# A change to a kernel

A Trainium2 kernel in raw Bass. Each change is traced through the code before it is run; then its result is given, and at the end why.

## The inputs

From the reference program:

~~~python
kernel_name = 'mk_flamingo_gated_d1_seqx_r4_173a1c'
~~~

The reference program's inputs, by name, type and shape:

~~~text
x: float32 [2, 1024, 256]
ctx_1024: float32 [2, 154, 256]
mask_BxS2_bf1: bool [2, 154]
g_xattn: float32 [1]
g_ffn: float32 [1]
L0_xattn_Wq: float32 [256, 256]
L0_xattn_bq: float32 [256]
L0_xattn_Wk: float32 [256, 256]
L0_xattn_bk: float32 [256]
L0_xattn_Wv: float32 [256, 256]
L0_xattn_bv: float32 [256]
L0_xattn_Wo: float32 [256, 256]
L0_xattn_bo: float32 [256]
L0_ffn_Wg: float32 [256, 8]
L0_ffn_W1: float32 [8, 256, 1024]
L0_ffn_b1: float32 [8, 1024]
L0_ffn_W2: float32 [8, 1024, 256]
L0_ffn_b2: float32 [8, 256]
~~~

## The kernel

This version passes the check below. Parts that the changes do not touch are left out, as marked.

~~~python
from contextlib import ExitStack
import concourse.bass as bass
import numpy as np
from concourse import mybir
P = 128
F32, F16, I32, U8 = mybir.dt.float32, mybir.dt.float16, mybir.dt.int32, mybir.dt.uint8
ALU = mybir.AluOpType
ACT = mybir.ActivationFunctionType
AX_X = mybir.AxisListType.X
N_HEADS = 16
TOP_K = 2
EPS = 1e-5
# ... lines 13 to 15 left out
def build(nc, x, ctx, mask, g_xattn, g_ffn, wq, bq, wk, bk, wv, bv, wo, bo, wg, w1, b1, w2, b2, out):
    B, L, D = x.shape
    S = ctx.shape[1]
    E = wg.shape[1]
    F = w1.shape[2]
    N = B * L
    T = N // P
    HD = D // N_HEADS
    VC = 32
    B2_ROWS = 33
    KC = D // P
    NPAIR = N_HEADS // 2
    UT = TILES_PER_UNIT * P
    U = N // UT
    UNITS_PER_BATCH = L // UT
    S2 = S - P
    SP = P + 32
    FC = F // P
    NT = (N * TOP_K + E * (P - 1)) // P
    TAB = (NT + 7) // 8 * 8
    W_CHUNK = 1024
    W_SCALE = 64.0
# ... lines 38 to 41 left out
    ROW_ONE = 96
# ... lines 43 to 46 left out
    x_t = x.rearrange("b l d -> (b l) d").rearrange("(t p) d -> p t d", p=P)
# ... lines 48 to 51 left out
    with es:
        def sb(name, shape, dt=F32):
            return es.enter_context(nc.sbuf_tensor(name, shape, dt))
        def sem(name):
            return es.enter_context(nc.semaphore(name))
# ... lines 57 to 59 left out
        bias_q, bias_o = sb("bias_q", [P, KC]), sb("bias_o", [P, D])
        gates, tanh_g = sb("gates", [P, 2]), sb("tanh_g", [P, 2])
        wg_sb = sb("wg_sb", [P, KC, E])
        b2x, b2_rows = sb("b2x", [B2_ROWS, E, D * 2], U8), sb("b2_rows", [B2_ROWS, P], F16)
        ident, pad_mask = sb("ident", [P, P]), sb("pad_mask", [P, 1])
# ... lines 65 to 68 left out
        W_stage = [sb(f"W_stage{i}", [P, W_CHUNK]) for i in range(2)]
        with ExitStack() as es_setup:
            outer, es = es, es_setup
            X_early = sb("X_early", [P, 4, D])
            b2_stage = sb("b2_stage", [B2_ROWS, E * D])
            sb("W2_early_place", [P, 27136 - 12288 - 1024], U8)
            ctx_a, ctx_b = sb("ctx_a", [P, B, D]), sb("ctx_b", [S2, B, D])
            W_nat = sb("W_nat", [P, 4, KC, D])
            WT_kv = sb("WT_kv", [P, 2, KC, D])
            ctxT = sb("ctxT", [P, KC, B, SP])
            ctxT_late = sb("ctxT_late", [P, KC, B, 4, SP - P])
            b1_nat = sb("b1_nat", [E * FC, P])
            bias_k, bias_v, bias_v_pad = sb("bias_k", [P, KC]), sb("bias_v", [P, D]), sb("bias_v_pad", [P, D])
            stats1 = sb("stats1", [P, T, 6])
            var1, newton1, half_bits1 = sb("var1", [P, T]), sb("newton1", [P, T]), sb("half_bits1", [P, T], I32)
            mask_u8, mask_f = sb("mask_u8", [P, B * S], U8), sb("mask_f", [P, B * S])
            mask_h = sb("mask_h", [P, B * S], F16)
            kf = sb("kf", [P, B, KC, S])
            kh, kl = sb("kh", [P, B, KC, S], F16), sb("kl", [P, B, KC, S], F16)
            v_a = [sb("v_a0", [P, N_HEADS, VC])]
            v_b = [sb("v_b0", [P, 4, 4, VC])]
# ... lines 90 to 92 left out
        with ExitStack() as es_attn:
            outer, es = es, es_attn
            WT_qo = sb("WT_qo", [P, 2, KC, D])
            kst = sb("kst", [P, B, NPAIR, 2, SP], F16)
# ... lines 97 to 100 left out
            qst = [sb(f"qst{i}", [P, NPAIR, UT], F16) for i in range(3)]
# ... lines 102 to 116 left out
        with ExitStack() as es_route:
            outer, es = es, es_route
            before = sb("before", [P, P], F16)
# ... lines 120 to 127 left out
            chosen16 = sb("chosen16", [P, T * E], F16)
# ... lines 129 to 142 left out
        xh, xl = ([sb(f"{n}{i}", [P, KC * P], F16) for i in range(3)] for n in ("xh", "xl"))
        h32 = [sb(f"h32_{i}", [P, FC // 2 * P]) for i in range(4)]
        hh, hl = ([sb(f"{n}{i}", [P, FC // 2 * P], F16) for i in range(4)] for n in ("hh", "hl"))
        y_sb = [sb(f"y_sb{i}", [P, D]) for i in range(3)]
        bank = [es.enter_context(nc.psum_tensor(f"bank{i}", [P, 512], F32)) for i in range(8)]
        XT_BANKS, Y_BANKS, H_BANKS = bank[4:6], bank[6:8], bank[0:4]
# ... lines 149 to 155 stand in the diff
        ctx_turned, ctxT0_made, ctxT1_made = sem("ctx_turned"), sem("ctxT0_made"), sem("ctxT1_made")
        w_turned, wT_made, b1_turned, b1_made = sem("w_turned"), sem("wT_made"), sem("b1_turned"), sem("b1_made")
        kv_filled, kv_made, mask_made = sem("kv_filled"), sem("kv_made"), sem("mask_made")
        kst_sp_landed, kst_pool_landed = sem("kst_sp_landed"), sem("kst_pool_landed")
        v_made, ctx_late_made, kst_late_made = sem("v_made"), sem("ctx_late_made"), sem("kst_late_made")
        bo_gated = sem("bo_gated")
        dve_step = sem("dve_step")
        ln1_done, x_biased = sem("ln1_done"), sem("x_biased")
        pv_evac = sem("pv_evac")
        a_filled, a_evac, q_filled, q_high, q_free = sem("a_filled"), sem("a_evac"), sem("q_filled"), sem("q_high"), sem("q_free")
        qst_landed = [sem(f"qst_landed{i}") for i in range(3)]
        max_landed = [sem(f"max_landed{i}") for i in range(3)]
        s1_filled, rowmax_done, negmax_done = sem("s1_filled"), sem("rowmax_done"), sem("negmax_done")
        s2_filled, exp_done, pv_done = sem("s2_filled"), sem("exp_done"), sem("pv_done")
        x2_done, ln2_done = sem("x2_done"), sem("ln2_done")
        xn2_stored = sem("xn2_stored")
        consts2_made = sem("consts2_made")
        w_staged, w_used, w_ready = [sem("w_staged0"), sem("w_staged1")], sem("w_used"), sem("w_ready")
        w_high = sem("w_high")
        exp_z_made, chosen_made, ranked = sem("exp_z_made"), sem("chosen_made"), sem("ranked")
        at_place_made, tab_filled, tables_made = sem("at_place_made"), sem("tab_filled"), sem("tables_made")
        b2_zeroed, b2_loaded, b2_high, b2_made, x2_stored = sem("b2_zeroed"), sem("b2_loaded"), sem("b2_high"), sem("b2_made"), sem("x2_stored")
        gathered = [sem(f"gathered{i}") for i in range(3)]
        xt_filled, xh_made, xl_made = sem("xt_filled"), sem("xh_made"), sem("xl_made")
        h_filled, gelu_done, hh_made, hl_made = sem("h_filled"), sem("gelu_done"), sem("hh_made"), sem("hl_made")
        h_used, y_made, scattered = sem("h_used"), sem("y_made"), sem("scattered")
        def x_unit(u):
            return X_early[:, 2 * u:2 * u + 2, :] if u < 2 else X_late[:, 2 * u - 4:2 * u - 2, :]
        ITEMS = NPAIR + 2
        FRAMES = range(U + 2)
        def live(u):
            return 0 <= u < U
        A_USES = [("xT", 0), ("xT", 1), ("maxT", 0), ("xT", 2)]
        A_USES += [(k, u + d) for u in FRAMES for k, d in (("xn2T", -2), ("outT", -1), ("attnT", -1), ("maxT", 1), ("xT", 3)) if live(u + d)]
        Q_USES = [("q", 0), ("q", 1), ("q", 2)]
        Q_USES += [(k, u + d) for u in FRAMES for k, d in (("logits", -2), ("outT", -1), ("wo", -1), ("q", 3)) if live(u + d)]
# ... lines 192 to 198 stand in the diff
                  for e in range(E) for k in range(KC)]
        chunks += [(w2[e, k * P:(k + 4) * P, :].rearrange("(c p) d -> p c d", p=P),
                    *(W2[:, v, e, k * D * 2:(k + 4) * D * 2].bitcast(F16) for v in range(2)))
                   for e in range(E) for k in range(0, FC, 4)]
        SETUP_CHUNKS = 4
# ... lines 204 to 210 stand in the diff
            for r in rs:
# ... lines 212 to 219 stand in the diff
        def send_query_low(engine, v):
            for r in range(4):
                engine.dma_start(qst[v % 3][32:64, r:NPAIR:4, :],
                                 ql[32 * r:32 * r + 32, :, :]).then_inc(qst_landed[v % 3], 16)
        block = es.enter_context(nc.Block())
        @block.sync
# ... lines 226 to 242 stand in the diff
                    sp.dma_start(qst[v % 3][ROW_MAX:ROWS, :, j * P:(j + 1) * P],
                                 negmaxT[16 * j:16 * j + 16, :].unsqueeze(1).broadcast_to([16, NPAIR, P])
                                 ).then_inc(max_landed[v % 3], 16)
            def send_query(v):
                sp.wait_ge(q_high, v + 1)
                if v >= 3:
                    sp.wait_ge(s2_filled, ITEMS * (v - 2))
                send_query_high(sp, v)
                sp.wait_ge(q_free, q_nth["q", v])
                send_query_low(sp, v)
# ... lines 253 to 255 left out
            for u in FRAMES:
                if live(u + 1):
                    send_maxima(u + 1)
                if live(u - 1):
                    v = u - 1
                    sp.wait_ge(ln2_done, v + 1)
                    sp.dma_start(xn2_t[:, 2 * v:2 * v + 2, :], xn2[:, :, :]).then_inc(xn2_stored, 16)
                    sp.dma_start(out_t[:, 2 * v:2 * v + 2, :], x_unit(v)).then_inc(x2_stored, 16)
                    if v == 0:
                        sp.dma_start(out[N:N + P, :], X_early[:, 0, :]).then_inc(x2_stored, 16)
                if live(u + 3):
                    send_query(u + 3)
            sp.wait_ge(x2_stored, 16 * (U + 1))
        @block.gpsimd
        def _(pool):
            nc.gpsimd.memset(ident[:, :], 0.0).then_inc(ident_zeroed, 1)
            nc.gpsimd.memset(pad_mask[:, :], 1.0).then_inc(ident_zeroed, 1)
            pool.wait_ge(ident_zeroed, 2)
            nc.gpsimd.affine_select(out=ident[:, :], in_=ident[:, :], compare_op=ALU.not_equal, fill=1.0, base=0,
                                    pattern=[[-1, P]], channel_multiplier=1).then_inc(consts_made, 1)
            for j in range(4):
                pool.wait_ge(consts_made, j + 1)
                part = pad_mask[32 * j:32 * j + 32, :]
# ... lines 279 to 281 left out
            for b in range(B):
                nc.gpsimd.memset(kst[:, b, :, :, :], 0.0).then_inc(kst_zeroed, 1)
            pool.wait_ge(kst_zeroed, B)
            for b in range(B):
                sel = kst[ROW_ONE:ROW_ONE + 32, b, :, :, 0:S].rearrange("p n a s -> p (n a) s")
                nc.gpsimd.affine_select(out=sel, in_=sel, compare_op=ALU.not_equal, fill=1.0, base=-1,
                                        pattern=[[-1, N_HEADS], [0, S]], channel_multiplier=1).then_inc(select_made, 1)
            def load(n):
                src = chunks[n][0]
                dst = W_stage[n % 2][:, :]
# ... lines 292 to 313 stand in the diff
            pool.wait_ge(q_free, len(Q_USES))
            pool.wait_ge(xn2_stored, 16 * U)
            nc.gpsimd.memset(ones[:, :], 1.0).then_inc(consts2_made, 1)
            nc.gpsimd.memset(before[:, :], 1.0).then_inc(consts2_made, 1)
            nc.gpsimd.memset(lower[:, :, :], 1.0).then_inc(consts2_made, 1)
# ... lines 319 to 343 left out
            pool.wait_ge(x2_stored, 16 * (U + 1))
            for t in range(NT):
                if t + 5 < NT:
# ... lines 347 to 373 stand in the diff
                    act.wait_ge(q_filled, q_nth["outT", v - 1])
                nc.scalar.activation(outT[:, n, :], PV_BANKS[n][:, :], ACT.Copy).then_inc(pv_evac, 1)
            def evacuate_x(v):
# ... lines 377 to 379 left out
                nc.scalar.activation(xnT[:, :, :].rearrange("p c t -> p (c t)"), A_BANK[:, :], ACT.Copy).then_inc(a_evac, 1)
            def query_high(v):
# ... lines 382 to 384 left out
                for c in range(KC):
                    ins = nc.scalar.activation(qh[:, c, :], Q_BANK[:, c * UT:(c + 1) * UT], ACT.Identity, bias=bias_q[:, c:c + 1])
                ins.then_inc(q_high, 1)
            def evacuate_maxima(v):
                act.wait_ge(a_filled, a_nth["maxT", v])
                if v >= 1:
                    act.wait_ge(max_landed[(v - 1) % 3], MAX_PER_USE * ((v - 1) // 3 + 1))
# ... lines 392 to 430 stand in the diff
                        g = ITEMS * u + i
                        act.wait_ge(s2_filled, g + 1)
                        if g >= 3:
# ... lines 434 to 439 stand in the diff
                        v = u - 2
                        act.wait_ge(a_filled, a_nth["xn2T", v])
                        act.wait_ge(q_filled, q_nth["wo", v])
                        nc.scalar.activation(xn2T[:, :, :, :].rearrange("p j c t -> p (j c t)"), A_BANK[:, :], ACT.Copy).then_inc(a_evac, 1)
                    if i == 4 and live(u - 1):
# ... lines 445 to 448 left out
                        nc.scalar.activation(attnT[:, :, :, :].rearrange("p j c t -> p (j c t)"), A_BANK[:, :], ACT.Copy).then_inc(a_evac, 1)
# ... lines 450 to 457 left out
                    if i in W_SLOTS[u]:
                        weights_high(SETUP_CHUNKS + w_steps.index((u, i)))
            act.wait_ge(q_free, len(Q_USES))
            act.wait_ge(xn2_stored, 16 * U)
            nc.scalar.activation(exp_z[:, :, :], Z[:, :, :], ACT.Exp, scale=-1.0).then_inc(exp_z_made, 1)
            def to_high(t):
# ... lines 464 to 466 left out
                nc.scalar.activation(xh[t % 3][:, :], XT_BANKS[t % 2][:, 0:KC * P], ACT.Copy).then_inc(xh_made, 1)
# ... lines 468 to 470 left out
            def gelu(s):
# ... lines 472 to 480 left out
                for m in range(FC // 2):
                    ins = nc.scalar.activation(h32[s % 4][:, m * P:(m + 1) * P], H_BANKS[s % 4][:, m * P:(m + 1) * P],
                                               ACT.Gelu_apprx_tanh, scale=1.0 / W_SCALE, bias=biases[m])
# ... lines 484 to 494 left out
        def _(dve):
            steps = [0]
            def step(ins):
# ... lines 498 to 512 stand in the diff
                step(ins)
                for j in range(2 * len(src)):
                    ins = nc.vector.bn_aggr(mv[:, j, :], stats[:, j, :])
                step(ins)
                step(nc.vector.tensor_scalar(var[:, :], mv[:, :, 1], EPS, None, ALU.add))
                step(nc.vector.tensor_scalar(half_bits[:, :], var[:, :].bitcast(I32), 1, None, ALU.logical_shift_right))
                nc.vector.tensor_scalar(var[:, :], var[:, :], -0.5, None, ALU.mult)
                step(nc.vector.tensor_scalar(rstd[:, :].bitcast(I32), half_bits[:, :], -1, RSQRT_MAGIC, ALU.mult, ALU.add))
            def refine_rstd(times, var, rstd, newton):
                for _ in range(times):
                    step(nc.vector.tensor_tensor(newton[:, :], rstd[:, :], rstd[:, :], ALU.mult))
                    step(nc.vector.tensor_tensor(newton[:, :], newton[:, :], var[:, :], ALU.mult))
                    step(nc.vector.scalar_tensor_tensor(out=rstd[:, :], in0=newton[:, :], scalar=1.5, in1=rstd[:, :], op0=ALU.add, op1=ALU.mult))
            def normalise(dst, src, mv, rstd):
                for j in range(2):
                    ins = nc.vector.tensor_scalar(dst[:, j, :], src[:, j, :], mv[:, j, 0:1], rstd[:, j:j + 1], ALU.subtract, ALU.mult)
                return ins
            def layernorm1(v):
                if v >= 1:
                    dve.wait_ge(q_filled, q_nth["q", v - 1])
                normalise(xn, x_unit(v), mv1[:, 2 * v:2 * v + 2, :], rstd1[:, 2 * v:2 * v + 2]).then_inc(ln1_done, 1)
# ... lines 534 to 538 left out
            def first_norm(units):
                for u in units:
                    dve.wait_ge(x_loaded[u], 16)
                tiles = slice(2 * units[0], 2 * units[-1] + 2)
                row_moments([x_unit(u) for u in units], stats1[:, tiles, :], mv1[:, tiles, :], var1[:, tiles], rstd1[:, tiles], half_bits1[:, tiles])
                refine_rstd(3, var1[:, tiles], rstd1[:, tiles], newton1[:, tiles])
            def query_low(v):
                dve.wait_ge(q_high, v + 1)
                if v >= 1:
                    dve.wait_ge(qst_landed[(v - 1) % 3], QST_PER_USE * ((v - 1) // 3 + 1))
                for c in range(KC):
                    ins = nc.vector.scalar_tensor_tensor(out=ql[:, c, :], in0=Q_BANK[:, c * UT:(c + 1) * UT], scalar=bias_q[:, c:c + 1],
                                                         in1=qh[:, c, :], op0=ALU.add, op1=ALU.subtract)
                ins.then_inc(q_free, 1)
            def reduce_maxima(v, n):
                g = 2 * NPAIR * v + n
                dve.wait_ge(s1_filled, g + 1)
                nc.vector.reduce_max(rowmax[:, 2 * n:2 * n + 2],
                                     S1_BANKS[g % 2][:, 0:2 * S].rearrange("p (a s) -> p a s", a=2),
                                     AX_X).then_inc(rowmax_done, 1)
            def negate_maxima(v):
                dve.wait_ge(rowmax_done, 2 * NPAIR * (v + 1))
                if v >= 1:
                    dve.wait_ge(a_filled, a_nth["maxT", v - 1])
                nc.vector.tensor_scalar(negmax[:, :], rowmax[:, :], -1.0, None, ALU.mult).then_inc(negmax_done, 1)
            def weights_low(n):
                if n == E * KC:
                    dve.wait_ge(kst_late_made, 1)
                if n == len(chunks) - 4:
                    dve.wait_ge(pv_done, ITEMS * UNITS_PER_BATCH)
                dve.wait_ge(w_high, n + 1)
# ... lines 570 to 581 stand in the diff
                                                    scalar=bias_k[:, c:c + 1], in1=mask_f[:, :].rearrange("p (b s) -> p b s", b=B),
                                                    op0=ALU.add, op1=ALU.mult))
                nc.vector.tensor_copy(kh[:, :, c, :], kf[:, :, c, :]).then_inc(kv_made, 1)
                dve.wait_ge(kv_made, 2 * c + 1)
                nc.vector.tensor_tensor(kl[:, :, c, :], kf[:, :, c, :], kh[:, :, c, :], ALU.subtract).then_inc(kv_made, 1)
            row = slice(ROW_ONE, ROW_ONE + 1)
            nc.vector.tensor_scalar(mask_h[row, :], mask_f[row, :], -MASK_ADDEND, MASK_ADDEND, ALU.mult, ALU.add).then_inc(mask_row_made, 1)
            dve.wait_ge(ctxT0_made, 1)
            dve.wait_ge(ctxT1_made, 1)
            nc.vector.tensor_copy(ctxT_late[:, :, :, :, :].rearrange("p k b j s -> p (k b) j s"),
# ... lines 592 to 609 stand in the diff
                                              bias_v[:, :].rearrange("p (h d) -> p h d", h=N_HEADS), ALU.add)
            ins.then_inc(v_made, 1)
            dve.wait_ge(kv_filled, 4)
            for b in range(B):
                for j in range(4):
                    rows = slice(32 * j, 32 * j + 32)
                    ins = nc.vector.scalar_tensor_tensor(
                        out=v_b[b][rows, :, j, 0:HD],
                        in0=V_BANKS[1][rows, b * D:(b + 1) * D].rearrange("p (q j d) -> p q j d", q=4, j=4)[:, :, j, :],
                        scalar=pad_mask[rows, 0:1],
# ... lines 620 to 650 stand in the diff
                        nc.vector.memset(b2_rows[0:1, :], 1.0)
                        nc.vector.memset(b2_rows[last, :], 1.0)
                        dve.wait_ge(b2_high, 1)
                        nc.vector.scalar_tensor_tensor(out=b2_low, in0=b2_stage[last, :], scalar=W_SCALE, in1=b2_low,
                                                       op0=ALU.mult, op1=ALU.subtract).then_inc(b2_made, 1)
# ... lines 656 to 659 left out
                    if i == 3 and live(u + 1):
                        negate_maxima(u + 1)
# ... lines 662 to 669 left out
                    if i == 4 and live(u + 3):
                        layernorm1(u + 3)
                    if i == 5 and live(u - 1):
                        v = u - 1
                        dve.wait_ge(q_filled, q_nth["wo", v])
                        dve.wait_ge(x_biased, v + 1)
                        unit = x_unit(v).rearrange("p j d -> p (j d)")
                        nc.vector.scalar_tensor_tensor(out=unit, in0=Q_BANK[:, :], scalar=tanh_g[:, 0:1], in1=unit,
                                                       op0=ALU.mult, op1=ALU.add).then_inc(q_free, 1)
                        dve.wait_ge(q_free, q_nth["wo", v])
# ... lines 680 to 682 left out
                    if i == 7 and live(u - 1):
# ... lines 684 to 686 left out
                        normalise(xn2, x_unit(v), mv, rstd).then_inc(ln2_done, 1)
# ... lines 688 to 704 left out
            nc.vector.tensor_scalar(chosen16[:, :], rank[:, :], float(TOP_K), None, ALU.is_lt).then_inc(chosen_made, 1)
# ... lines 706 to 730 left out
            for n in range(0, M, PLACES):
                nc.vector.tensor_tensor(at_place[:, n:n + PLACES, :], place_f[:, n:n + PLACES].unsqueeze(2).broadcast_to([P, PLACES, P]),
                                        iota_slot[:, :].unsqueeze(1).broadcast_to([P, PLACES, P]), ALU.is_equal).then_inc(at_place_made, 1)
# ... lines 734 to 742 left out
            nc.vector.scalar_tensor_tensor(out=scatter_tab[:, :], in0=empty[:, :], scalar=spare_row[:, 0:1], in1=token_m1[:, :],
                                           op0=ALU.mult, op1=ALU.add).then_inc(tables_made, 1)
            def to_low(t):
                dve.wait_ge(xh_made, t + 1)
                nc.vector.tensor_tensor(xl[t % 3][:, :], XT_BANKS[t % 2][:, 0:KC * P], xh[t % 3][:, :], ALU.subtract).then_inc(xl_made, 1)
            def split_h(s):
# ... lines 749 to 753 left out
                nc.vector.tensor_tensor(hl[s % 4][:, :], h32[s % 4][:, :], hh[s % 4][:, :], ALU.subtract).then_inc(hl_made, 1)
            def weigh_y(t):
# ... lines 756 to 758 left out
                nc.vector.tensor_scalar(y_sb[t % 3][:, :], Y_BANKS[t % 2][:, 0:D], gate_tab[:, t:t + 1], None, ALU.mult).then_inc(y_made, 1)
# ... lines 760 to 769 left out
        def _(pe):
            pe.wait_ge(consts_made, 1)
            pe.wait_ge(ctx_loaded, 32)
            for b in range(B):
# ... lines 774 to 776 left out
                ins.then_inc(ctx_turned, 1)
# ... lines 778 to 782 left out
            pe.wait_ge(wk_loaded, 16)
            turn_weights(1, bank[2])
            pe.wait_ge(wq_loaded, 16)
            turn_weights(0, bank[3])
            pe.wait_ge(ctxT0_made, 1)
            pe.wait_ge(ctxT1_made, 1)
# ... lines 789 to 802 left out
            def softmax_v(g):
# ... lines 804 to 811 left out
                for a in range(2):
                    rhs = probs[:, g % 3, a, :]
                    if kind == "pair":
                        q, j = divmod(2 * n + a, 4)
                        dst, lhs = PV_BANKS[q // 2][VC * j:VC * (j + 1), q % 2 * UT:(q % 2 + 1) * UT], v_a[b][:, 2 * n + a, :]
                    else:
                        dst, lhs = PV_BANKS[n][:, a * UT:(a + 1) * UT], v_b[b][:, 2 * n + a, :, :].rearrange("p j c -> p (j c)")
                    ins = nc.tensor.matmul(dst, lhs, rhs, start=(i % 5 == 0 and a == 0), stop=(i % 5 == 4), skip_group_check=True)
                ins.then_inc(pv_done, 1)
            def max_scores(v, n):
                b = v // UNITS_PER_BATCH
                g = 2 * NPAIR * v + n
                j, p = divmod(n, NPAIR)
# ... lines 825 to 832 stand in the diff
                    pe.wait_ge(rowmax_done, g - 1)
                nc.tensor.matmul(S1_BANKS[g % 2][:, 0:2 * S].rearrange("p (a s) -> p a s", a=2), qst[v % 3][0:ROW_MAX, p, j * P:(j + 1) * P],
                                 kst[0:ROW_MAX, b, p, :, 0:S], start=True, stop=True).then_inc(s1_filled, 1)
            def turn_values(j, dst):
                for q in range(4):
                    ins = nc.tensor.transpose(dst[:, q * P:(q + 1) * P], outT[:, q // 2, q % 2 * UT + j * P:q % 2 * UT + (j + 1) * P], ident[:, :])
                return ins
            def turn_x(v):
                a_use("xT", v)
                pe.wait_ge(ln1_done, v + 1)
                for c in range(KC):
                    for j in range(2):
                        ins = nc.tensor.transpose(A_BANK[:, c * UT + j * P:c * UT + (j + 1) * P], xn[:, j, c * P:(c + 1) * P], ident[:, :])
# ... lines 846 to 853 left out
            def turn_maxima(v):
                a_use("maxT", v)
                pe.wait_ge(negmax_done, v + 1)
                nc.tensor.transpose(A_BANK[0:2 * N_HEADS, 0:P], negmax[:, :], ident[:, :]).then_inc(a_filled, 1)
# ... lines 858 to 860 left out
            pe.wait_ge(wv_loaded, 16)
            turn_weights(2, bank[0])
            pe.wait_ge(wo_loaded, 16)
# ... lines 864 to 870 stand in the diff
            ins.then_inc(kv_filled, 1)
            pe.wait_ge(ctx_late_made, 1)
            for b in range(B):
                for k in range(KC):
# ... lines 875 to 885 stand in the diff
                max_scores(1, n)
            for u in FRAMES:
                for i in range(ITEMS):
                    if i == 0 and live(u - 1):
                        softmax_v(ITEMS * u - 1)
                    if live(u):
# ... lines 892 to 903 left out
                        if kind == "pair":
                            for a in range(2):
                                ins = nc.tensor.matmul(dst[:, a * UT:(a + 1) * UT], kst[0:ROWS, b, n, a, 0:P], qst[u % 3][0:ROWS, n, :],
# ... lines 907 to 1005 left out
            def layer1(t, m, weights):
# ... lines 1007 to 1018 left out
                if m % (FC // 2) == FC // 2 - 1:
                    ins.then_inc(h_filled, 1)
            def layer2(t, m, both, row):
                s = 2 * t + m // (FC // 2)
                if m == 0 and t >= 2:
                    pe.wait_ge(y_made, t - 1)
                if m % (FC // 2) == 0:
# ... lines 1026 to 1030 left out
                nc.tensor.matmul(y, hh[s % 4][:, cut], both[0], start=False, stop=False)
                nc.tensor.matmul(y, hh[s % 4][:, cut], both[1], start=False, stop=False)
                ins = nc.tensor.matmul(y, hl[s % 4][:, cut], both[0], start=False, stop=(m == FC - 1))
                if m % (FC // 2) == FC // 2 - 1:
                    ins.then_inc(h_used, 1)
            turn(0)
            pe.wait_ge(b2_made, 1)
            pe.wait_ge(w_ready, len(chunks))
            pe.wait_ge(tables_made, 1)
            load_experts(0)
            expert = {}
            for s in range(2 * NT + LEAD):
                if s % 2 == 0 and s < 2 * NT:
                    expert[s // 2] = pe.snap(pe_expert[s // 2], min_val=0, max_val=E - 1)
                for m in range(FC // 2 * (s % 2), FC // 2 * (s % 2 + 1)):
                    t, m2 = s // 2, (m + FC // 2) % FC
# ... lines 1047 to 1060 left out
_INS = ["x", "ctx_1024", "mask_BxS2_bf1", "g_xattn", "g_ffn", "L0_xattn_Wq", "L0_xattn_bq", "L0_xattn_Wk", "L0_xattn_bk",
        "L0_xattn_Wv", "L0_xattn_bv", "L0_xattn_Wo", "L0_xattn_bo", "L0_ffn_Wg", "L0_ffn_W1", "L0_ffn_b1", "L0_ffn_W2", "L0_ffn_b2"]
def kernel(**inputs):
# ... lines 1064 to 1075 left out
    B, L, D = inputs["x"].shape
# ... lines 1077 to 1080 left out
~~~

## The check

Each version is built for the chip and then run in the instruction-level simulator with its race detector on. The run must end, and the outputs must be finite and agree with the reference within bounds. A version can fail by a data race, a semaphore race, a deadlock, NaN or inf, wrong values, a read of memory that it has not written, or a refusal by the build. The simulator fills memory that was never written with NaN and refuses most reads of bytes that still belong to an earlier tile.

## Change 1, to the kernel above

~~~diff
--- before.py
+++ after.py
@@ -149,7 +149,7 @@
         K_BANKS, V_BANKS = bank[6:8], (bank[3], bank[2])
         S2_BANKS, PV_BANKS, A_BANK, Q_BANK, S1_BANKS = bank[0:2], bank[2:4], bank[4], bank[5], bank[6:8]
         x_loaded = [sem(f"x_loaded{u}") for u in range(U)]
-        ctx_loaded, bias_loaded = sem("ctx_loaded"), sem("bias_loaded")
+        ctx_loaded, mask_loaded, kq_bias_loaded, bias_loaded = (sem(n) for n in ("ctx_loaded", "mask_loaded", "kq_bias_loaded", "bias_loaded"))
         wk_loaded, wq_loaded, wv_loaded, wo_loaded = (sem(f"{n}_loaded") for n in ("wk", "wq", "wv", "wo"))
         kst_zeroed, ident_zeroed, consts_made, select_made = sem("kst_zeroed"), sem("ident_zeroed"), sem("consts_made"), sem("select_made")
         mask_row_made, mask_row_landed, tanh_made = sem("mask_row_made"), sem("mask_row_landed"), sem("tanh_made")
@@ -192,7 +192,7 @@
         a_nth = {use: n + 1 for n, use in enumerate(A_USES)}
         q_nth = {use: n + 1 for n, use in enumerate(Q_USES)}
         QST_PER_USE, MAX_PER_USE = 12 * 16, 2 * 16
-        KST_LANDED = 16 * 12
+        KST_SP, KST_POOL = 16 * 8, 16 * 16
         def item_heads(i):
             return ("pair", i - 1 - i // 5) if i % 5 else ("late", i // 5)
         chunks = [(w1[e, k * P:(k + 1) * P, :], *(W1[:, v, e, k * F * 2:(k + 1) * F * 2].bitcast(F16) for v in range(2)))
@@ -204,7 +204,7 @@
         W_SLOTS = {u: ((0, 3, 7), (0, 3, 6, 8))[u % 2] if u < U else () for u in FRAMES}
         w_steps = [(u, i) for u in FRAMES for i in W_SLOTS[u]]
         assert len(w_steps) == len(chunks) - SETUP_CHUNKS
-        bias_at = {0: 0, **{SETUP_CHUNKS + w_steps.index((u - 1, W_SLOTS[u - 1][0])): u for u in range(1, U)}}
+        bias_at = {SETUP_CHUNKS: 0, **{SETUP_CHUNKS + w_steps.index((u - 1, W_SLOTS[u - 1][0])): u for u in range(1, U)}}
         def max_items(u, i):
             return [(u + 1, NPAIR + 2 * i + k) for k in range(2)] if i < 4 else [(u + 2, 2 * (i - 6) + k) for k in range(2)] if i >= 6 else []
         def stack_keys(engine, grp, src, rs, landed):
@@ -212,8 +212,8 @@
                 row = 32 * grp + 16 * (r % 2)
                 engine.dma_start(kst[row:row + 16, :, r // 2:NPAIR:4, r % 2, 0:S],
                                  src[16 * r:16 * r + 16, :, :, :].rearrange("p b c s -> p (b c) s")).then_inc(landed, 16)
-        def send_query_high(engine, v):
-            for grp in (0, 2):
+        def send_query_high(engine, v, groups=(0, 2)):
+            for grp in groups:
                 for r in range(4):
                     engine.dma_start(qst[v % 3][32 * grp:32 * grp + 32, r:NPAIR:4, :],
                                      qh[32 * r:32 * r + 32, :, :]).then_inc(qst_landed[v % 3], 16)
@@ -226,17 +226,23 @@
         def _(sp):
             sp.dma_start(ctx_a[:, :, :], ctx[:, 0:P, :].rearrange("b s d -> s b d")).then_inc(ctx_loaded, 16)
             sp.dma_start(ctx_b[:, :, :], ctx[:, P:S, :].rearrange("b s d -> s b d")).then_inc(ctx_loaded, 16)
-            for n, w, loaded in ((1, wk, wk_loaded), (0, wq, wq_loaded)):
+            sp.dma_start(x_unit(0), x_t[:, 0:2, :]).then_inc(x_loaded[0], 16)
+            for n, w, loaded in ((0, wq, wq_loaded), (2, wv, wv_loaded), (3, wo, wo_loaded)):
                 sp.dma_start(W_nat[:, n, :, :], w.rearrange("(c p) d -> p c d", p=P)).then_inc(loaded, 16)
-            sp.dma_start(x_unit(0), x_t[:, 0:2, :]).then_inc(x_loaded[0], 16)
-            for n, w, loaded in ((2, wv, wv_loaded), (3, wo, wo_loaded)):
-                sp.dma_start(W_nat[:, n, :, :], w.rearrange("(c p) d -> p c d", p=P)).then_inc(loaded, 16)
-            for u in range(1, U):
+            for u in range(1, 4):
                 sp.dma_start(x_unit(u), x_t[:, 2 * u:2 * u + 2, :]).then_inc(x_loaded[u], 16)
             sp.wait_ge(kst_zeroed, 2)
             sp.wait_ge(kv_made, 2 * KC - 1)
             stack_keys(sp, 0, kh, range(8), kst_sp_landed)
-            stack_keys(sp, 1, kh, range(4), kst_sp_landed)
+            sp.wait_ge(select_made, 2)
+            sp.wait_ge(mask_row_made, 1)
+            for b in range(B):
+                sp.dma_start(kst[ROW_ONE:ROW_ONE + 1, b, :, :, 0:S].rearrange("p n a s -> p (n a) s"),
+                             mask_h[ROW_ONE:ROW_ONE + 1, b * S:(b + 1) * S].unsqueeze(1).broadcast_to([1, N_HEADS, S])).then_inc(mask_row_landed, 16)
+            sp.wait_ge(q_high, 1)
+            send_query_high(sp, 0, (2,))
+            for u in range(4, U):
+                sp.dma_start(x_unit(u), x_t[:, 2 * u:2 * u + 2, :]).then_inc(x_loaded[u], 16)
             def send_maxima(v):
                 sp.wait_ge(a_evac, a_nth["maxT", v])
                 for j in range(2):
@@ -292,22 +298,27 @@
                 if len(src.shape) == 3:
                     dst = dst.rearrange("p (c d) -> p c d", c=4)
                 pool.dma_start(dst, src).then_inc(w_staged[n % 2], 16)
+            pool.wait_ge(x_loaded[0], 16)
             load(0)
-            load(1)
             pool.wait_ge(kst_zeroed, 2)
+            pool.wait_ge(kv_made, 2 * KC - 1)
+            stack_keys(pool, 1, kh, range(8), kst_pool_landed)
             pool.wait_ge(kv_made, 2 * KC)
             stack_keys(pool, 2, kl, range(8), kst_pool_landed)
-            stack_keys(pool, 1, kh, range(4, 8), kst_pool_landed)
+            load(1)
             pool.wait_ge(select_made, B)
             nc.gpsimd.memset(b2_stage[:, :], 0.0).then_inc(b2_zeroed, 1)
             pool.wait_ge(b2_zeroed, 1)
-            pool.wait_ge(bo_gated, 1)
-            for n in range(len(chunks)):
+            for n, (_, high, low) in enumerate(chunks):
                 if n in bias_at:
                     u = bias_at[n]
+                    pool.wait_ge(bo_gated, 1)
                     pool.wait_ge(ln1_done, u + 1)
                     nc.gpsimd.tensor_tensor(x_unit(u), x_unit(u),
                                             bias_o[:, :].unsqueeze(1).broadcast_to([P, 2, D]), ALU.add).then_inc(x_biased, 1)
+                if n < SETUP_CHUNKS:
+                    pool.wait_ge(w_high, n + 1)
+                    nc.gpsimd.tensor_tensor(low, W_stage[n % 2][:, :], high, ALU.subtract).then_inc(w_ready, 1)
                 if n + 2 < len(chunks):
                     pool.wait_ge(w_ready, n + 1)
                     load(n + 2)
@@ -347,27 +358,23 @@
                     gather(t + 5)
                 scatter(t)
             pool.wait_ge(scattered, 16 * NT)
-        BIAS_DMAS = 9
+        BIAS_DMAS = 6
         @block.scalar
         def _(act):
+            act.dma_start(W_nat[:, 1, :, :], wk.rearrange("(c p) d -> p c d", p=P)).then_inc(wk_loaded, 16)
+            act.dma_start(mask_u8[:, :], mask.rearrange("b s -> (b s)").partition_broadcast(P)).then_inc(mask_loaded, 16)
             with nc.allow_non_contiguous_dma(reason="bias columns"):
-                act.dma_start(bias_q[:, :], bq.rearrange("(c p) -> p c", p=P)).then_inc(bias_loaded, 16)
-                act.dma_start(bias_k[:, :], bk.rearrange("(c p) -> p c", p=P)).then_inc(bias_loaded, 16)
-            act.dma_start(bias_v[:, :], bv.partition_broadcast(P)).then_inc(bias_loaded, 16)
-            act.dma_start(bias_o[:, :], bo.partition_broadcast(P)).then_inc(bias_loaded, 16)
-            act.dma_start(gates[:, 0:1], g_xattn.partition_broadcast(P)).then_inc(bias_loaded, 16)
-            act.dma_start(gates[:, 1:2], g_ffn.partition_broadcast(P)).then_inc(bias_loaded, 16)
-            act.dma_start(mask_u8[:, :], mask.rearrange("b s -> (b s)").partition_broadcast(P)).then_inc(bias_loaded, 16)
-            act.dma_start(wg_sb[:, :, :], wg.rearrange("(c p) e -> p c e", p=P)).then_inc(bias_loaded, 16)
-            act.dma_start(b1_nat[:, :], b1.rearrange("e (m p) -> (e m) p", p=P)).then_inc(bias_loaded, 16)
-            act.wait_ge(bias_loaded, 16 * BIAS_DMAS)
-            nc.scalar.activation(tanh_g[:, :], gates[:, :], ACT.Tanh).then_inc(tanh_made, 1)
+                act.dma_start(bias_k[:, :], bk.rearrange("(c p) -> p c", p=P)).then_inc(kq_bias_loaded, 16)
+                act.dma_start(bias_q[:, :], bq.rearrange("(c p) -> p c", p=P)).then_inc(kq_bias_loaded, 16)
             def weights_high(n):
                 if n == E * KC:
                     act.wait_ge(x2_stored, 16 * 3)
                     act.wait_ge(b2_made, 1)
                 act.wait_ge(w_staged[n % 2], 16 * (n // 2 + 1))
-                nc.scalar.activation(chunks[n][1], W_stage[n % 2][:, :], ACT.Copy, scale=W_SCALE).then_inc(w_high, 1)
+                ins = nc.scalar.activation(chunks[n][1], W_stage[n % 2][:, :], ACT.Copy, scale=W_SCALE)
+                if n < SETUP_CHUNKS:
+                    ins = nc.scalar.activation(W_stage[n % 2][:, :], W_stage[n % 2][:, :], ACT.Copy, scale=W_SCALE)
+                ins.then_inc(w_high, 1)
             def evacuate_values(v, n):
                 act.wait_ge(pv_done, ITEMS * v + 5 * (n + 1))
                 if v >= 1:
@@ -392,39 +399,41 @@
                 nc.scalar.activation(negmaxT[:, :], A_BANK[0:2 * N_HEADS, 0:P], ACT.Copy).then_inc(a_evac, 1)
             act.wait_ge(ctx_turned, 1)
             nc.scalar.activation(ctxT[:, :, 0, 0:S], bank[0][:, 0:KC * SP].rearrange("p (c s) -> p c s", c=KC)[:, :, 0:S], ACT.Copy).then_inc(ctxT0_made, 1)
+            act.dma_start(bias_v[:, :], bv.partition_broadcast(P)).then_inc(bias_loaded, 16)
+            act.dma_start(bias_o[:, :], bo.partition_broadcast(P)).then_inc(bias_loaded, 16)
             for n, dst in enumerate((WT_kv[:, 0, :, :], WT_qo[:, 0, :, :])):
                 act.wait_ge(w_turned, n + 1)
                 nc.scalar.activation(dst.rearrange("p c d -> p (c d)"), bank[2 + n][:, :], ACT.Copy).then_inc(wT_made, 1)
+            act.dma_start(gates[:, 0:1], g_xattn.partition_broadcast(P)).then_inc(bias_loaded, 16)
+            act.dma_start(gates[:, 1:2], g_ffn.partition_broadcast(P)).then_inc(bias_loaded, 16)
+            act.dma_start(wg_sb[:, :, :], wg.rearrange("(c p) e -> p c e", p=P)).then_inc(bias_loaded, 16)
+            act.dma_start(b1_nat[:, :], b1.rearrange("e (m p) -> (e m) p", p=P)).then_inc(bias_loaded, 16)
             evacuate_x(0)
+            act.wait_ge(kq_bias_loaded, 32)
             query_high(0)
             act.wait_ge(q_high, 1)
-            send_query_high(act, 0)
+            send_query_high(act, 0, (0,))
             act.wait_ge(q_free, q_nth["q", 0])
             send_query_low(act, 0)
-            act.wait_ge(select_made, 2)
-            act.wait_ge(mask_row_made, 1)
-            for b in range(B):
-                act.dma_start(kst[ROW_ONE:ROW_ONE + 1, b, :, :, 0:S].rearrange("p n a s -> p (n a) s"),
-                              mask_h[ROW_ONE:ROW_ONE + 1, b * S:(b + 1) * S].unsqueeze(1).broadcast_to([1, N_HEADS, S])).then_inc(mask_row_landed, 16)
             for n, dst in enumerate((WT_kv[:, 1, :, :], WT_qo[:, 1, :, :])):
                 act.wait_ge(w_turned, n + 3)
                 nc.scalar.activation(dst.rearrange("p c d -> p (c d)"), bank[n][:, :], ACT.Copy).then_inc(wT_made, 1)
-            weights_high(0)
+            act.wait_ge(bias_loaded, 16 * BIAS_DMAS)
+            nc.scalar.activation(tanh_g[:, :], gates[:, :], ACT.Tanh).then_inc(tanh_made, 1)
             evacuate_x(1)
             query_high(1)
-            weights_high(1)
+            weights_high(0)
             act.wait_ge(b1_turned, 1)
             nc.scalar.activation(b1T[:, :, :].bitcast(F32).rearrange("p e m -> p (e m)"), bank[0][:, 0:E * FC], ACT.Copy).then_inc(b1_made, 1)
             act.wait_ge(b2_zeroed, 1)
             for row in (0, B2_ROWS - 1):
                 act.dma_start(b2_stage[row:row + 1, :], b2.rearrange("e d -> (e d)").unsqueeze(0)).then_inc(b2_loaded, 16)
+            weights_high(1)
             evacuate_maxima(0)
             evacuate_x(2)
             query_high(2)
-            act.wait_ge(b2_loaded, 32)
-            nc.scalar.activation(b2x[:, :, :].bitcast(F16).rearrange("p e d -> p (e d)"), b2_stage[:, :], ACT.Copy, scale=W_SCALE).then_inc(b2_high, 1)
-            for n in range(2, SETUP_CHUNKS):
-                weights_high(n)
+            weights_high(2)
+            weights_high(3)
             for u in FRAMES:
                 for i in range(ITEMS):
                     if live(u):
@@ -434,6 +443,9 @@
                             act.wait_ge(pv_done, g - 2)
                         nc.scalar.activation(probs[:, g % 3, :, :].rearrange("p a t -> p (a t)"), S2_BANKS[g % 2][:, :],
                                              ACT.Exp, scale=SCORE_SCALE).then_inc(exp_done, 1)
+                    if u == 0 and i == 4:
+                        act.wait_ge(b2_loaded, 32)
+                        nc.scalar.activation(b2x[:, :, :].bitcast(F16).rearrange("p e d -> p (e d)"), b2_stage[:, :], ACT.Copy, scale=W_SCALE).then_inc(b2_high, 1)
                     if i == 0 and live(u - 1):
                         evacuate_values(u - 1, 1)
                     if i == 0 and live(u - 2):
@@ -498,15 +510,10 @@
                 steps[0] += 1
                 ins.then_inc(dve_step, 1)
                 dve.wait_ge(dve_step, steps[0])
+            two_ones = float(np.array([1.0, 1.0], np.float16).view(np.float32)[0])
             for i in range(3):
-                nc.vector.memset(qst[i][ROW_ONE:ROW_ONE + 1, :, :], 1.0)
+                nc.vector.memset(qst[i][ROW_ONE:ROW_ONE + 1, :, :].bitcast(F32), two_ones)
             nc.vector.memset(ctxT[:, :, :, S:SP], 0.0)
-            for b in range(B):
-                nc.vector.memset(v_b[b][:, :, :, :], 0.0)
-                ins = nc.vector.memset(v_a[b][:, :, :], 0.0)
-            step(ins)
-            for b in range(B):
-                nc.vector.memset(v_a[b][:, :, HD:HD + 1], 1.0)
             def row_moments(src, stats, mv, var, rstd, half_bits):
                 for j in range(2 * len(src)):
                     ins = nc.vector.bn_stats(stats[:, j, :], src[j // 2][:, j % 2, :])
@@ -570,12 +577,13 @@
                 _, high, low = chunks[n]
                 nc.vector.scalar_tensor_tensor(out=low, in0=W_stage[n % 2][:, :], scalar=W_SCALE, in1=high,
                                                op0=ALU.mult, op1=ALU.subtract).then_inc(w_ready, 1)
+            dve.wait_ge(ctx_turned, 2)
+            nc.vector.tensor_copy(ctxT[:, :, 1, 0:S], bank[1][:, 0:KC * SP].rearrange("p (c s) -> p c s", c=KC)[:, :, 0:S]).then_inc(ctxT1_made, 1)
+            dve.wait_ge(mask_loaded, 16)
+            step(nc.vector.tensor_copy(mask_f[:, :], mask_u8[:, :]))
             first_norm([0])
             layernorm1(0)
-            dve.wait_ge(ctx_turned, 2)
-            nc.vector.tensor_copy(ctxT[:, :, 1, 0:S], bank[1][:, 0:KC * SP].rearrange("p (c s) -> p c s", c=KC)[:, :, 0:S]).then_inc(ctxT1_made, 1)
-            dve.wait_ge(bias_loaded, 16 * BIAS_DMAS)
-            step(nc.vector.tensor_copy(mask_f[:, :], mask_u8[:, :]))
+            dve.wait_ge(kq_bias_loaded, 32)
             for c in range(KC):
                 dve.wait_ge(kv_filled, c + 1)
                 step(nc.vector.scalar_tensor_tensor(out=kf[:, :, c, :], in0=K_BANKS[c][:, 0:B * S].rearrange("p (b s) -> p b s", b=B),
@@ -592,18 +600,28 @@
                                   ctxT[:, :, :, P:SP].rearrange("p k b s -> p (k b) s").unsqueeze(2).broadcast_to([P, KC * B, 4, SP - P])
                                   ).then_inc(ctx_late_made, 1)
             query_low(0)
+            for b in range(B):
+                nc.vector.memset(v_b[b][:, :, :, :], 0.0)
+                ins = nc.vector.memset(v_a[b][:, :, :], 0.0)
+            step(ins)
+            first_norm([1, 2, 3])
+            layernorm1(1)
+            for b in range(B):
+                nc.vector.memset(v_a[b][:, :, HD:HD + 1], 1.0)
             dve.wait_ge(consts_made, 5)
-            nc.vector.tensor_scalar(bias_v_pad[:, :], bias_v[:, :], pad_mask[:, 0:1], None, ALU.mult)
-            dve.wait_ge(tanh_made, 1)
-            nc.vector.tensor_scalar(bias_o[:, :], bias_o[:, :], tanh_g[:, 0:1], None, ALU.mult).then_inc(bo_gated, 1)
-            first_norm([1, 2])
-            layernorm1(1)
             for j in range(4):
                 for b in range(B):
                     nc.vector.tensor_copy(v_b[b][32 * j:32 * j + 32, :, j, HD:HD + 1],
                                           pad_mask[32 * j:32 * j + 32, :].unsqueeze(1).broadcast_to([32, 4, 1]))
-            query_low(1)
-            weights_low(0)
+            for n in range(2 * NPAIR):
+                if n == NPAIR:
+                    query_low(1)
+                reduce_maxima(0, n)
+            negate_maxima(0)
+            layernorm1(2)
+            dve.wait_ge(tanh_made, 1)
+            nc.vector.tensor_scalar(bias_o[:, :], bias_o[:, :], tanh_g[:, 0:1], None, ALU.mult).then_inc(bo_gated, 1)
+            step(nc.vector.tensor_scalar(bias_v_pad[:, :], bias_v[:, :], pad_mask[:, 0:1], None, ALU.mult))
             dve.wait_ge(kv_filled, 3)
             for b in range(B):
                 ins = nc.vector.tensor_tensor(v_a[b][:, :, 0:HD], V_BANKS[0][:, b * D:(b + 1) * D].rearrange("p (h d) -> p h d", h=N_HEADS),
@@ -620,31 +638,24 @@
                         in1=bias_v_pad[rows, :].rearrange("p (q j d) -> p q j d", q=4, j=4)[:, :, j, :],
                         op0=ALU.mult, op1=ALU.add)
             ins.then_inc(v_made, 1)
-            for landed in (kst_sp_landed, kst_pool_landed):
-                dve.wait_ge(landed, KST_LANDED)
+            dve.wait_ge(kst_sp_landed, KST_SP)
+            dve.wait_ge(kst_pool_landed, KST_POOL)
             dve.wait_ge(mask_row_landed, 16 * B)
             for b in range(B):
                 ins = nc.vector.tensor_copy(kst_late[b][:, :, :].rearrange("p n (a s) -> p (n a) s", a=2),
                                             kst[:, b, :, :, P:SP].rearrange("p n a s -> p (n a) s"))
             ins.then_inc(kst_late_made, 1)
-            weights_low(1)
-            for n in range(2 * NPAIR):
-                reduce_maxima(0, n)
-            negate_maxima(0)
-            layernorm1(2)
             for n in range(NPAIR):
                 reduce_maxima(1, n)
             query_low(2)
-            for n in range(2, SETUP_CHUNKS):
-                weights_low(n)
             for u in FRAMES:
                 for i in range(ITEMS):
                     for v, n in max_items(u, i):
                         if live(v):
                             reduce_maxima(v, n)
-                    if u == 0 and i == 1:
-                        first_norm(list(range(3, U)))
                     if u == 0 and i == 5:
+                        first_norm(list(range(4, U)))
+                    if u == 1 and i == 0:
                         last = slice(B2_ROWS - 1, B2_ROWS)
                         b2_low = b2x[last, :, :].bitcast(F16).rearrange("p e d -> p (e d)")
                         step(nc.vector.memset(b2_rows[:, :], 0.0))
@@ -825,8 +836,8 @@
                 if n == 0:
                     pe.wait_ge(qst_landed[v % 3], QST_PER_USE * (v // 3 + 1))
                     if v == 0:
-                        for landed in (kst_sp_landed, kst_pool_landed):
-                            pe.wait_ge(landed, KST_LANDED)
+                        pe.wait_ge(kst_sp_landed, KST_SP)
+                        pe.wait_ge(kst_pool_landed, KST_POOL)
                         pe.wait_ge(mask_row_landed, 16 * B)
                         pe.wait_ge(kv_made, 2 * KC)
                 if g >= 2:
@@ -864,7 +875,12 @@
             turn_weights(3, bank[1])
             turn_x(1)
             query(1)
+            pe.wait_ge(bias_loaded, 16 * BIAS_DMAS)
             pe.wait_ge(wT_made, 3)
+            nc.tensor.transpose(bank[0][:, 0:E * FC], b1_nat[:, :], ident[0:E * FC, 0:E * FC]).then_inc(b1_turned, 1)
+            for n in range(2 * NPAIR):
+                max_scores(0, n)
+            turn_maxima(0)
             for b in range(B):
                 for k in range(KC):
                     ins = nc.tensor.matmul(V_BANKS[0][:, b * D:(b + 1) * D], ctxT[:, k, b, 0:P], WT_kv[:, 1, k, :], start=(k == 0), stop=(k == KC - 1))
@@ -875,11 +891,6 @@
                     ins = nc.tensor.matmul(V_BANKS[1][:, b * D:(b + 1) * D], ctxT_late[:, k, b, :, :].rearrange("p j s -> p (j s)"),
                                            WT_kv[:, 1, k, :], start=(k == 0), stop=(k == KC - 1))
             ins.then_inc(kv_filled, 1)
-            pe.wait_ge(bias_loaded, 16 * BIAS_DMAS)
-            nc.tensor.transpose(bank[0][:, 0:E * FC], b1_nat[:, :], ident[0:E * FC, 0:E * FC]).then_inc(b1_turned, 1)
-            for n in range(2 * NPAIR):
-                max_scores(0, n)
-            turn_maxima(0)
             turn_x(2)
             query(2)
             for n in range(NPAIR):
~~~

### Trace

1. Hunks in order.
- Semaphores: `mask_loaded` and `kq_bias_loaded` split off `bias_loaded`.
- `KST_LANDED` becomes `KST_SP = 16*8` and `KST_POOL = 16*16`.
- `bias_at`: the key of unit 0 moves from 0 to `SETUP_CHUNKS`.
- `send_query_high` takes `groups`.
- SP: loads reordered, 8 key DMAs, the mask rows, group 2 of qst[0], then x units 4 and up.
- Pool: `load(1)` later, 16 key DMAs, low halves of chunks 0 to 3 with `w_ready`, `bo_gated` wait inside the loop.
- ACT: wk and mask loads, `BIAS_DMAS = 6`, second in-place activation on `W_stage`, tanh later, b2 high part at u=0, i=4.
- DVE: bitcast memset of qst, v memsets later, first norms [0], [1,2,3], [4..], unit 0 maxima before v, no setup `weights_low`, b2 low part at u=1, i=0.
- PE: b1 transpose into bank[0], `max_scores(0, n)` and `turn_maxima(0)` ahead of the V matmuls.

2. DMA counts. `bias_loaded`: bias_v, bias_o, two gates, wg, b1 make 6, equal to `BIAS_DMAS`. `kq_bias_loaded`: two DMAs, waited at 32. `mask_loaded`: one, waited at 16. kst on SP: `range(8)` for group 0 gives 128. Pool: group 1 and group 2, 16 DMAs, 256. qst[0]: group 2 from SP (4), group 0 from ACT (4), low (4) gives 12, which is `QST_PER_USE / 16`. Every wait takes the full total, so completion order among DMAs does not matter, as the Trainium skill page on DMA requires.

3. Does the memset of `two_ones` keep the ones? Two fp16 ones are bits 0x3C003C00, a normal fp32 number exactly representable; row 96 holds NPAIR*UT fp16 elements, an even count. The bytes read back as fp16 1.0.

4. v buffers. `memset` of v_a and v_b, then `step(ins)`, then the ones column and the pad_mask copies. The later V writes go to `0:HD`, beside the ones column. `bias_v_pad` is stepped before its read, and `tanh_made` comes after ACT waited for all 96 of `bias_loaded`, covering bias_v and bias_o.

5. PE order. b1's transpose writes bank[0], whose last reader is the ACT copy that makes `wT_made` 3; `pe.wait_ge(wT_made, 3)` stands before it. `max_scores(0, n)` writes banks 6 and 7, the K banks, after `pe.wait_ge(kv_made, 2 * KC)`. Could DVE and PE wait on each other? DVE reduces n = 0..7, then `query_low(1)` needs `q_high` 2, which ACT gives after query(1), issued by PE before the maxima, and qst_landed[0], already needed by max_scores. Then n = 8..15, `negate_maxima(0)`, which feeds `turn_maxima(0)`. Only then does DVE wait for `kv_filled` 3, and PE reaches those matmuls. No cycle.

6. ACT order. `weights_high(0)` needs load(0), which Pool issues after x_loaded[0]. `b1_turned` needs the bias DMAs, issued earlier on ACT. `b2_zeroed` needs Pool past `kv_made` 4, given by DVE's key loop. `evacuate_maxima(0)` and `evacuate_x(2)` keep the order in `A_USES`. This part advances.

7. Chunk halves. For n<4 ACT writes high = fp16(64 W), then replaces W_stage with 64 W; Pool subtracts after `w_high` n+1. The value equals the old one, and GpSimd touches SBUF only. Pool's `load(n + 2)` waits for `w_ready` n+1.

8. Who increments `w_ready`? Pool for 0..3, DVE's `weights_low` from 4 on. load(4) goes out after Pool's `w_ready` 3. ACT's high(4) waits only for w_staged[0] at 48, and the printed part of DVE's low(4) waits only for `w_high` 5. Neither waits for Pool's subtraction of chunk 3. So Pool's wait for `w_ready` 4 might be met by DVE's increment, and load(5) would be issued into W_stage[1] without a wait that shows the subtraction complete. The DVE call site in frame 0 is among lines left out, so its timing is not visible; the hazard is possible, depending on schedule.

9. `bias_at`, evaluated by hand. SETUP_CHUNKS = 4. W_SLOTS[0] = (0,3,7), W_SLOTS[1] = (0,3,6,8), so w_steps starts (0,0),(0,3),(0,7),(1,0). The first entry is {4: 0}. The comprehension for u=1 asks `w_steps.index((0, 0))` = 0, so its key is 4+0 = 4 with value 1. A dict keeps the later value: 4 maps to 1, and unit 0 is gone. For u=2 the key is 4+3 = 7; for u=3 it is 4+7 = 11. Before the change unit 0 had key 0, distinct from 4. Thus the dict now has U-1 entries instead of U.

10. Consequence. Pool's loop does `if n in bias_at` and adds one to `x_biased` per entry: at n=4 unit 1, at n=7 unit 2, and so on to unit U-1. The total is U-1. DVE at i == 5 of frame v+1 does `dve.wait_ge(x_biased, v + 1)`. v=0 wants 1: met by unit 1's addition, so unit 0 goes on without its output bias. v=1 wants 2: met by unit 2's. The last, v=U-1, wants U, while at most U-1 ever arrives. DVE stops in frame U; ln2_done U never comes, SP stops in its last store, and Pool waits for `q_free` at `len(Q_USES)`. No other increment of `x_biased` appears in the printed lines.

11. Remaining places. first_norm([1,2,3]) covers layernorm1(3) at u=0, i=4; units 4 on are normed at u=0, i=5, before layernorm1(4) at u=1. SP loads units 4 on without waiting for those norms. `b2_high` at u=0, i=4 on ACT precedes DVE's wait at u=1, i=0. Those close.

12. Weighing. The key collision in `bias_at` leaves one `x_biased` increment missing on every schedule, so the last unit's wait is never met. The missing bias on unit 0 would give wrong values, but the run would not end to show them. The shared `w_ready` of step 8 would be met earlier in the run, yet it depends on schedule and left-out lines; it is the second candidate. The forecast is a hang.

Verdict before the run: it deadlocks (chance of passing: 3 in 100).

### Result

The version failed with a semaphore race.

~~~text
SemaphoreRace: DVE (I-2998) increments semaphore 167:w_ready from 4 to 5 and is not ordered after Pool (I-303)'s wait for it >= 4, which can be met by Pool (I-301) (incremented it to 4) and also by this update: on hardware the wait may pass after either.
~~~

## Trying a fix

Step 8 found the race: I-301 is Pool's subtraction of chunk 3, I-303 its wait for 4, I-2998 DVE's first `weights_low`. DVE must first wait for Pool's four increments. Steps 9 and 10 found the `bias_at` collision; unit 0 needs a free key below unit 1's.

~~~diff
--- before.py
+++ after.py
@@ -205,5 +205,5 @@
         w_steps = [(u, i) for u in FRAMES for i in W_SLOTS[u]]
         assert len(w_steps) == len(chunks) - SETUP_CHUNKS
-        bias_at = {SETUP_CHUNKS: 0, **{SETUP_CHUNKS + w_steps.index((u - 1, W_SLOTS[u - 1][0])): u for u in range(1, U)}}
+        bias_at = {SETUP_CHUNKS - 1: 0, **{SETUP_CHUNKS + w_steps.index((u - 1, W_SLOTS[u - 1][0])): u for u in range(1, U)}}
         def max_items(u, i):
             return [(u + 1, NPAIR + 2 * i + k) for k in range(2)] if i < 4 else [(u + 2, 2 * (i - 6) + k) for k in range(2)] if i >= 6 else []
@@ -570,4 +570,6 @@
                 nc.vector.tensor_scalar(negmax[:, :], rowmax[:, :], -1.0, None, ALU.mult).then_inc(negmax_done, 1)
             def weights_low(n):
+                if n == SETUP_CHUNKS:
+                    dve.wait_ge(w_ready, SETUP_CHUNKS)
                 if n == E * KC:
                     dve.wait_ge(kst_late_made, 1)
~~~

DVE's increment to 5 now comes after all four that Pool's wait counts, so only the subtraction of chunk 3 can meet it. Key 3 restores unit 0's addition and the total of U. Pool now waits for `bo_gated` at n=3, but ACT's `tanh_made` and DVE's gating need none of Pool's later work, so no cycle appears. The main risk is an overlap or a wait in left-out lines that the early stop hid. Chance of passing: 82 in 100.

The patched version passed the check.

The run confirms that both edits together build, end and agree with the reference; no run tested either alone, and the patched version was not run on a chip. The new wait cures the race, since load(5) can no longer pass before Pool's subtraction of chunk 3. It gives up the freedom of DVE's chunk 4 to run beside that subtraction. A wait on ACT before chunk 4's `w_high` increment would give the same order.

## Why change 1 failed

A wait for at least a count is safe from an increment that it did not count when that increment is ordered after the wait, or after the increments that the wait counted. In the failing version DVE's first increment had neither order. In the original kernel DVE alone incremented `w_ready`, so each later increment followed the counted ones in its own instruction stream.

The second fault has its own rule: each unit needs a distinct key in `bias_at`, because a repeated key drops one `x_biased` increment.

By the code, an early pass issues load(5) into `W_stage[1]` without a wait that shows chunk 3's subtraction complete. That timing was not run.

The trace in hindsight. Step 8 found the exact fault: "Pool's wait for `w_ready` 4 might be met by DVE's increment". Step 12 went wrong by placing it second because "it depends on schedule and left-out lines". It was assumed that the race must occur in time to be reported. The checker asks only for ordering, and here the missing order does not depend on timing. The DVE call site was not needed to suspect this. After its wait at n=3, Pool's next printed signals are load(5) and the `x_biased` increment at n=4. Chunk 4's path uses load(4), and DVE's printed wait on `x_biased` first comes in frame 1, while chunk 4 belongs to slot (0,0). The point is also met at chunk 3, long before frame U.

The second fault, in steps 9 and 10, holds by recount, but the hang itself was not run. The patched version lacks it, since unit 0 now has key `SETUP_CHUNKS - 1` = 3.

To carry over. When part of a producer's work moves to another engine but keeps its semaphore, check for each wait whether the other engine's next increment is ordered after it, or after the increments that it counts. If it is ordered after neither and could meet the wait in place of an increment that the wait counts, forecast a semaphore race ahead of any fault met later in the run, however unlikely the timing.
